# A change to a kernel

A Trainium2 kernel in Tile for eight cores. Each change is traced through the code before it is run; then its result is given, and at the end why.

## The inputs

From the reference program:

~~~python
kernel_name = 'mk_conv_attn_hybrid_d2_conv_nhwc768_r4_7e7bc7'
~~~

The reference program's inputs, by name, type and shape, before any split over the cores:

~~~text
x: bfloat16 [8, 32, 32, 192]
L0_conv_qkv_w: bfloat16 [192, 576]
L0_conv_qkv_b: bfloat16 [576]
L0_conv_proj_w: bfloat16 [192, 192]
L0_conv_proj_b: bfloat16 [192]
L0_conv_rel_pos_h: bfloat16 [63, 16]
L0_conv_rel_pos_w: bfloat16 [63, 16]
L1_attn_Wq: bfloat16 [192, 192]
L1_attn_bq: bfloat16 [192]
L1_attn_Wk: bfloat16 [192, 192]
L1_attn_bk: bfloat16 [192]
L1_attn_Wv: bfloat16 [192, 192]
L1_attn_bv: bfloat16 [192]
L1_ffn_W1: bfloat16 [16, 192, 192]
L1_ffn_b1: bfloat16 [16, 192]
L1_ffn_W2: bfloat16 [16, 192, 192]
L1_ffn_b2: bfloat16 [16, 192]
L1_ffn_Wg: bfloat16 [16, 192]
L1_ffn_bg: bfloat16 [16]
~~~

## The kernel

This version passes the check below.

~~~python
import ml_dtypes
import numpy as np
from contextlib import ExitStack
import concourse.bass as bass
from concourse import mybir
from concourse.kernels.custom_comms.mesh import tile_mesh_allgather_device
BF = mybir.dt.bfloat16
F32 = mybir.dt.float32
U32 = mybir.dt.uint32
ACTF = mybir.ActivationFunctionType
OP = mybir.AluOpType
def input_shard_spec():
    return {"x": (("core_a", "core_b", "hbm"), None, None, None)}
def consts_np():
    c = {}
    c["ident"] = np.eye(128)
    oha = np.zeros((128, 8, 128))
    for kt in range(8):
        for q in range(128):
            m = (q % 4) * 4 + kt % 4
            for j in range(4):
                oha[32 * j + 16 + m, kt, q] = 1.0
    c["oha"] = oha.reshape(128, 1024)
    ohb = np.zeros((128, 128))
    for q in range(128):
        for j in range(4):
            ohb[32 * j + q // 4, q] = 1.0
    c["ohb"] = ohb
    ea = np.zeros((63, 8, 4, 2, 16))
    for tt in range(8):
        for cc in range(4):
            for hf in range(2):
                for m in range(16):
                    qw, kw = 8 * cc + tt, 4 * hf + m % 4 + 8 * (m // 4)
                    ea[qw - kw + 31, tt, cc, hf, m] = 1.0
    c["ea"] = ea.reshape(63, 1024)
    eb = np.zeros((63, 32, 32))
    for qh in range(32):
        for kh in range(32):
            eb[qh - kh + 31, qh, kh] = 1.0
    c["eb"] = eb.reshape(63, 1024)
    sel = np.zeros((16, 16, 128))
    for e in range(16):
        sel[e, e, :] = 1.0
    c["sel"] = sel.reshape(16, 16 * 128)
    ch = np.arange(192)
    gm = (ch[:, None] // 6 == ch[None, :] // 6) / 6.0
    return c, gm
GROUP = [list(range(8))]
def kernel(tc, ins, outs):
    nc = tc.nc
    V, S, G, T, SY = nc.vector, nc.scalar, nc.gpsimd, nc.tensor, nc.sync
    cnp, gmat = consts_np()
    x = ins["x"]
    out = outs[0]
    with ExitStack() as es:
        cp = es.enter_context(tc.sbuf_pool(name="const", bufs=1))
        big = es.enter_context(tc.sbuf_pool(name="big", bufs=1))
        wk = es.enter_context(tc.sbuf_pool(name="work", bufs=2))
        pp = es.enter_context(tc.sbuf_pool(name="pp", bufs=5))
        up = es.enter_context(tc.psum_pool(name="up", bufs=1))
        mp = es.enter_context(tc.psum_pool(name="mp", bufs=2))
        dp = es.enter_context(tc.tile_pool(name="dp", bufs=1, space=bass.MemoryType.DRAM))
        def sb(name, shape, dt=BF, tag=None):
            return big.tile(shape, dt, name=name, tag=tag or name)
        def m32(name="m"):
            return mp.tile([128, 512], F32, tag="m", name=name)
        def m16(name="mb"):
            return mp.tile([128, 1024], BF, tag="m", name=name)
        ses = es.enter_context(ExitStack())
        scp = ses.enter_context(tc.psum_pool(name="scp", bufs=1))
        es.enter_context(tc.manual_schedule(engines={mybir.EngineType.PE}))
        xsb = sb("xsb", [128, 8, 192])
        xv = x[0].rearrange("h w c -> (h w) c").rearrange("(p t) c -> p t c", p=128)
        def const(name, shape):
            arr = cnp[name].astype(ml_dtypes.bfloat16)
            d = nc.inline_tensor(arr, name="c_" + name)
            t = cp.tile(shape, BF, name="k_" + name)
            return d, t
        ident_d, ident = const("ident", [128, 128])
        SY.dma_start(out=ident[:], in_=ident_d[:])
        SY.dma_start(out=xsb[:, 0:4, :], in_=xv[:, 0:4, :])
        S.dma_start(out=xsb[:, 4:8, :], in_=xv[:, 4:8, :])
        relw = sb("relw", [63, 4, 32])
        relh = sb("relh", [63, 4, 32])
        V.memset(relw[:].rearrange("p a b -> p (a b)").bitcast(U32), 0)
        V.memset(relh[:].rearrange("p a b -> p (a b)").bitcast(U32), 0)
        S.dma_start(out=relw[:, :, 0:16], in_=ins["L0_conv_rel_pos_w"][:, :].unsqueeze(1).to_broadcast([63, 4, 16]))
        S.dma_start(out=relh[:, :, 0:16], in_=ins["L0_conv_rel_pos_h"][:, :].unsqueeze(1).to_broadcast([63, 4, 16]))
        eab = sb("eab", [63, 2048], tag="hx")
        ea, eb = eab[:, 0:1024], eab[:, 1024:2048]
        for nm, t in (("ea", ea), ("eb", eb)):
            SY.dma_start(out=t, in_=nc.inline_tensor(cnp[nm].astype(ml_dtypes.bfloat16), name="c_" + nm)[:])
        w1A = sb("w1A", [128, 576])
        w1B = sb("w1B", [65, 576])
        SY.dma_start(out=w1A[:], in_=ins["L0_conv_qkv_w"][0:128, :])
        SY.dma_start(out=w1B[0:64, :], in_=ins["L0_conv_qkv_w"][128:192, :])
        SY.dma_start(out=w1B[64:65, :], in_=ins["L0_conv_qkv_b"][:].unsqueeze(0))
        gm_d = nc.inline_tensor(gmat.astype(np.float32), name="c_gm")
        gmA = cp.tile([128, 192], F32, name="gmA")
        gmB = cp.tile([64, 192], F32, name="gmB")
        SY.dma_start(out=gmA[:], in_=gm_d[0:128, :])
        SY.dma_start(out=gmB[:], in_=gm_d[128:192, :])
        oha_d, oha = const("oha", [128, 1024])
        SY.dma_start(out=oha[:], in_=oha_d[:])
        ohb_d, ohb = const("ohb", [128, 128])
        SY.dma_start(out=ohb[:], in_=ohb_d[:])
        eps5 = cp.tile([128, 1], F32, name="eps5")
        V.memset(eps5[:], 1e-5)
        wtmp = cp.tile([128, 1], F32, name="wtmp")
        S.preload_act_table_set("natural_log_exp_and_others")
        S.activation(wtmp[:], eps5[:], ACTF.Exp)
        ZZ = sb("ZZ", [128, 12288], tag="Z")
        ZA = ZZ[:, 0:8192].rearrange("p (a b c d e) -> p a b c d e", a=8, b=4, c=2, d=4)
        ZB = ZZ[:, 8192:12288].rearrange("p (a b c) -> p a b c", a=32, b=4)
        V.memset(ZZ[:, 8192:12288].bitcast(U32), 0)
        V.memset(ZZ[:, 0:4096].bitcast(U32), 0)
        def pad_alloc(name):
            pa = sb(name + "pA", [128, 3, 4, 32])
            pb = sb(name + "pB", [65, 3, 4, 32])
            G.memset(pa[:].rearrange("p g j c -> p (g j c)").bitcast(U32), 0)
            G.memset(pb[:].rearrange("p g j c -> p (g j c)").bitcast(U32), 0)
            return pa, pb
        def pad_fill(p, a, b, off):
            G.tensor_copy(p[0][:, :, :, 0:16], a[:, off:off + 192].rearrange("p (g j c) -> p g j c", g=3, j=4))
            G.tensor_copy(p[1][:, :, :, 0:16], b[:, off:off + 192].rearrange("p (g j c) -> p g j c", g=3, j=4))
        xnA = sb("xnA", [128, 1024])
        xnB = sb("xnB", [65, 1024])
        G.memset(xnB[64:65, :], 1.0)
        mhalf = cp.tile([128, 8], F32, name="mhalf")
        G.memset(mhalf[:], -0.5)
        wq = pad_alloc("wq")
        wk_ = pad_alloc("wk")
        pad_fill(wk_, w1A, w1B, 192)
        pad_fill(wq, w1A, w1B, 0)
        G.memset(ZZ[:, 4096:8192].bitcast(U32), 0)
        KV = sb("KV", [128, 6144], tag="X1")
        Va1 = KV[:, 0:3072].rearrange("p (a b c) -> p a b c", a=8, b=12)
        Ka = KV[:, 3072:6144].rearrange("p (a b) -> p a b", a=3)
        G.memset(Va1, 1.0)
        oTA = sb("oTA", [128, 512])
        oTB = sb("oTB", [65, 512])
        G.memset(oTB[64:65, :], 1.0)
        Va2 = sb("Va2", [128, 8, 12, 32])
        G.memset(Va2[:], 1.0)
        ones1 = cp.tile([1, 128], BF, name="ones1")
        G.memset(ones1[:], 1.0)
        px = scp.tile([128, 1536], F32, tag="sc3", name="px")
        xTA = px[:, 0:512].bitcast(BF)
        xTB = px[:, 512:1024].bitcast(BF)
        for tt in range(8):
            T.transpose(xTA[:, tt * 128:(tt + 1) * 128], xsb[:, tt, 0:128], ident[:])
        for tt in range(8):
            T.transpose(xTB[0:64, tt * 128:(tt + 1) * 128], xsb[:, tt, 128:192], ident[:])
        def fill_rel():
            zc = sb("zc", [128, 2048], tag="X2")
            mh = scp.tile([128, 1024], F32, tag="sc2", name="mh")
            mz = [m32("mz") for _ in range(2)]
            for h in range(2):
                T.matmul(mh[:, h * 512:h * 512 + 512], lhsT=relh[:].rearrange("p a b -> p (a b)"), rhs=eb[:, h * 512:h * 512 + 512], start=True, stop=True)
            for h in range(2):
                T.matmul(mz[h][:], lhsT=relw[:].rearrange("p a b -> p (a b)"), rhs=ea[:, h * 512:h * 512 + 512], start=True, stop=True)
            S.copy(zc[:, 1024:2048], mh[:])
            for h in range(2):
                S.copy(zc[:, h * 512:h * 512 + 512], mz[h][:])
            za = ZA.rearrange("p a b c d e -> p (a b c) d e")
            for j in range(4):
                r = slice(32 * j, 32 * j + 32)
                eng = (S.copy if j % 2 else V.tensor_copy)
                eng(ZB[r, :, j, :], zc[r, 1024:2048].rearrange("p (a m) -> p a m", m=32))
            for j in range(4):
                r = slice(32 * j, 32 * j + 32)
                eng = (S.copy if j % 2 else V.tensor_copy)
                eng(za[r, :, j, 16:32], zc[r, 0:1024].rearrange("p (a m) -> p a m", m=16))
        fill_rel()
        stA = wk.tile([128, 2, 6], F32, tag="gst", name="gstA")
        stB = wk.tile([128, 2, 6], F32, tag="gst", name="gstB")
        gs = wk.tile([128, 4], F32, tag="gs", name="gs")
        for h in range(2):
            V.bn_stats(stA[:, h, :], xTA[:, h * 512:h * 512 + 512])
        mvA = wk.tile([128, 2], F32, tag="gmv", name="mvA")
        V.bn_aggr(mvA[:], stA[:])
        for h in range(2):
            V.bn_stats(stB[0:64, h, :], xTB[0:64, h * 512:h * 512 + 512])
        mvB = wk.tile([128, 2], F32, tag="gmv", name="mvB")
        V.bn_aggr(mvB[0:64, :], stB[0:64])
        V.tensor_copy(gs[0:64, 2:3], mvB[0:64, 0:1])
        V.scalar_tensor_tensor(gs[0:64, 3:4], mvB[0:64, 0:1], mvB[0:64, 0:1], mvB[0:64, 1:2], OP.mult, OP.add)
        V.tensor_copy(gs[:, 0:1], mvA[:, 0:1])
        V.scalar_tensor_tensor(gs[:, 1:2], mvA[:, 0:1], mvA[:, 0:1], mvA[:, 1:2], OP.mult, OP.add)
        gps = up.tile([128, 512], F32, tag="u", name="gps")
        T.matmul(gps[:, 0:2], lhsT=gmA[:, 0:128], rhs=gs[:, 0:2], start=True, stop=False)
        T.matmul(gps[:, 0:2], lhsT=gmB[:, 0:128], rhs=gs[0:64, 2:4], start=False, stop=True)
        T.matmul(gps[0:64, 4:6], lhsT=gmA[:, 128:192], rhs=gs[:, 0:2], start=True, stop=False)
        T.matmul(gps[0:64, 4:6], lhsT=gmB[:, 128:192], rhs=gs[0:64, 2:4], start=False, stop=True)
        def norm_coef(n, ps, nm):
            g = wk.tile([128, 2], F32, tag="ngg", name="ngg" + nm)
            V.tensor_copy(g[0:n, :], ps)
            var = wk.tile([128, 1], F32, tag="ngv", name="ngv" + nm)
            V.scalar_tensor_tensor(var[0:n, :], g[0:n, 0:1], g[0:n, 0:1], g[0:n, 1:2], OP.mult, OP.subtract)
            lv = wk.tile([128, 1], F32, tag="ngl", name="ngl" + nm)
            S.activation(lv[0:n, :], var[0:n, :], ACTF.Ln, scale=-1.0, bias=eps5[0:n, :])
            rs = wk.tile([128, 1], F32, tag="ngr", name="ngr" + nm)
            S.activation(rs[0:n, :], lv[0:n, :], ACTF.Exp, scale=-0.5)
            nb = wk.tile([128, 1], F32, tag="ngb", name="ngb" + nm)
            V.scalar_tensor_tensor(nb[0:n, :], g[0:n, 0:1], -1.0, rs[0:n, :], OP.mult, OP.mult)
            return rs, nb
        wm = scp.tile([128, 1024], F32, tag="sc2", name="wm")
        def keep_warm(n, dst=None):
            d = wm if dst is None else dst
            for i in range(n):
                T.matmul(d[:, 0:512], lhsT=ident[:], rhs=w1A[:, 0:512], start=True, stop=True)
        keep_warm(12)
        rsA, nbA = norm_coef(128, gps[:, 0:2], "A")
        rsB, nbB = norm_coef(64, gps[0:64, 4:6], "B")
        for h in range(2):
            c = slice(h * 512, h * 512 + 512)
            V.tensor_scalar(xnA[:, c], xTA[:, c], rsA[:], nbA[:], OP.mult, OP.add)
            S.activation(xnB[0:64, c], xTB[0:64, c], ACTF.Identity, scale=rsB[0:64, :], bias=nbB[0:64, :])
        Qa = [[sb("Qa%d%d" % (a, b), [128, 3, 512], tag="Q%d%d" % (a, b)) for b in range(2)] for a in range(2)]
        RW = sb("RW", [128, 3, 1024])
        def proj_T(dst_ps, w, g, sA_, sB_, blk):
            c = slice(blk * 512, blk * 512 + 512)
            T.matmul(dst_ps, lhsT=w[0][:, g].rearrange("p j c -> p (j c)"), rhs=sA_[:, c], start=True, stop=False)
            T.matmul(dst_ps, lhsT=w[1][:, g].rearrange("p j c -> p (j c)"), rhs=sB_[:, c], start=False, stop=True)
        def k1(g, blk):
            ps = m32("k1ps")
            proj_T(ps[:], wk_, g, xnA, xnB, blk)
            c = slice(blk * 512, blk * 512 + 512)
            V.tensor_tensor(Ka[:, g, c], ps[:], oha[:, c], OP.add)
        def q1_parts(g, blk, first=False):
            st = {}
            c = slice(blk * 512, blk * 512 + 512)
            ev = S.copy if first else V.tensor_copy
            def p0():
                ps = m32("q1ps")
                proj_T(ps[:], wq, g, xnA, xnB, blk)
                st["q"] = wk.tile([128, 512], BF, tag="qT", name="qT")
                ev(st["q"][:], ps[:])
            def pa(a):
                qT = st["q"]
                ra = m32("ra")
                for tl in range(4):
                    for cc in range(4):
                        lw = ZA[:, blk * 4 + tl, cc, a].rearrange("p j m -> p (j m)")
                        rq = qT[:, tl * 128:(tl + 1) * 128].rearrange("p (h c) -> p c h", c=4)[:, cc, :]
                        ro = ra[:, tl * 128:(tl + 1) * 128].rearrange("p (h c) -> p c h", c=4)[:, cc, :]
                        T.matmul(ro, lhsT=lw, rhs=rq, start=True, stop=True)
                if not first:
                    keep_warm(1, m32("kw"))
                V.scalar_tensor_tensor(Qa[a][blk][:, g, :], qT[:], 0.25, ra[:], OP.mult, OP.add)
            def pb():
                qT = st["q"]
                rb = m32("rb")
                for qh in range(32):
                    rq = qT[:].rearrange("p (t q) -> p t q", t=4)[:, :, 4 * qh:4 * qh + 4]
                    ro = rb[:].rearrange("p (t q) -> p t q", t=4)[:, :, 4 * qh:4 * qh + 4]
                    T.matmul(ro, lhsT=ZB[:, qh].rearrange("p j m -> p (j m)"), rhs=rq, start=True, stop=True)
                ev(RW[:, g, c], rb[:])
            return [p0, pb, lambda: pa(0), lambda: pa(1)]
        def vproj(dst, sA_, sB_, wvA, wvB, t0):
            ps = m32("vps")
            for u in range(2):
                c = slice((t0 + u) * 128, (t0 + u) * 128 + 128)
                o = ps[:, u * 192:u * 192 + 192]
                T.matmul(o, lhsT=sA_[:, c], rhs=wvA, start=True, stop=False)
                T.matmul(o, lhsT=sB_[:, c], rhs=wvB, start=False, stop=True)
            V.tensor_copy(dst[:, t0:t0 + 2, :, 0:16], ps[:, 0:384].rearrange("p (t h c) -> p t h c", t=2, h=12))
        U_all = {}
        done = set()
        class Stream:
            def __init__(self):
                self.kind = {}
                self.cur = None
                self.pool = scp
                self.seq = [("sc2", 2, False), ("sc3", 3, True)]
                self.dense = False
                self.warm = (1, 1)
                self.hist = []
                self.ready = []
            def start(self, seq):
                self.flush()
                self.seq = seq
                self.warm = (2, 0)
            def bank(self, u):
                tag, w, _ = self.seq[0]
                if self.cur is None:
                    self.cur = self.pool.tile([128, w * 512], F32, tag=tag, name="sct")
                    self.pt = pp.tile([128, w * 512], BF, tag="P%d" % w, name="P")
                    self.units = []
                b = len(self.units)
                self.units.append((u, self.cur[:, b * 512:b * 512 + 512], self.pt[:, b * 512:b * 512 + 512]))
                if len(self.units) == w:
                    self.flush()
            def flush(self):
                if self.cur is None:
                    return
                w = len(self.units) * 512
                scores, scale, _ = self.kind[self.units[0][0][2]]
                if not self.seq[0][2]:
                    keep_warm(self.warm[1 if self.dense else 0], self.cur)
                scores(self.units)
                S.activation(self.pt[:, 0:w], self.cur[:, 0:w], ACTF.Exp, scale=scale)
                self.hist.append(self.units)
                self.cur = None
                end = self.seq[0][2]
                self.seq = self.seq[1:] + self.seq[:1]
                if end:
                    bgd.run_urgent()
                    if bgd.two:
                        bgd.light()
                        self.emit_av(2)
                        self.dense = bgd.heavy() > 0
                    else:
                        n = bgd.begin()
                        bgd.run(n // 2)
                        self.emit_av(2)
                        bgd.run(n - n // 2)
            def emit_av(self, keep):
                while len(self.hist) > keep:
                    self.ready += self.hist.pop(0)
                while len(self.ready) >= 4 or (keep == 0 and self.ready):
                    k = self.ready[0][0][2]
                    b = [u for u in self.ready[:4] if u[0][2] == k]
                    self.kind[k][2](b)
                    self.ready = self.ready[len(b):]
            def drain(self):
                self.flush()
                self.emit_av(0)
                bgd.run_urgent()
        class Background:
            def __init__(self):
                self.q = []
                self.credit = 0.0
                self.rate = 0.0
                self.urgent = []
                self.two = False
                self.L, self.D = [], []
                self.dr = 0.0
            def light(self):
                for _ in range(2 if len(self.L) > 7 else 1):
                    if self.L and isinstance(self.L[0], tuple):
                        if self.L[0] not in done:
                            return
                        self.L.pop(0)
                    if self.L:
                        self.L.pop(0)()
            def heavy(self):
                self.credit = min(self.credit + self.dr, 2.0)
                n = 0
                while self.D and self.credit >= 1.0:
                    if isinstance(self.D[0], tuple):
                        if self.D[0] not in done:
                            return n
                        self.D.pop(0)
                        continue
                    self.D.pop(0)()
                    self.credit -= 1.0
                    n += 1
                return n
            def block(self, L, D):
                self.L += L
                self.D += D
                self.dr = len(self.D) / 6.0
            def run_urgent(self):
                u, self.urgent = self.urgent, []
                for f in u:
                    f()
            def add(self, fns, n):
                self.q += list(fns)
                self.rate = len(self.q) / float(max(n, 1))
            def begin(self):
                if not self.q:
                    self.credit = 0.0
                    return 0
                self.credit = min(self.credit + self.rate, 8.0)
                n = min(int(self.credit), 3)
                self.credit -= n
                return n
            def run(self, n):
                while self.q and n > 0:
                    if isinstance(self.q[0], tuple):
                        if self.q[0] not in done:
                            return
                        self.q.pop(0)
                        continue
                    self.q.pop(0)()
                    n -= 1
            def flush(self):
                self.run_urgent()
                for l in (self.L, self.D):
                    while l:
                        f = l.pop(0)
                        if not isinstance(f, tuple):
                            f()
                while self.q:
                    f = self.q.pop(0)
                    if not isinstance(f, tuple):
                        f()
        bgd = Background()
        rcall = sb("rcall", [128, 192], F32)
        def norm_o(g, n, U, O, rc, key):
            nt = n // 128
            ub = wk.tile([128, 512], BF, tag="ub", name="ub")
            V.tensor_copy(ub[:, 0:n], U[:, 0:n])
            def rest():
                tp = m16("utp")
                for tl in range(nt):
                    T.transpose(tp[:, tl * 128:(tl + 1) * 128], ub[:, tl * 128:(tl + 1) * 128], ident[:])
                tv = tp[:, 0:n].rearrange("p (t j c) -> p t j c", t=nt, j=4)
                r4 = rc.rearrange("p (t j o) -> p t j o", t=nt, j=4)
                V.reciprocal(r4, tv[:, :, :, 16:17])
                V.tensor_tensor(O[:, 0:nt, g * 64:(g + 1) * 64].rearrange("p t (j c) -> p t j c", j=4),
                                tv[:, :, :, 0:16], r4.to_broadcast([128, nt, 4, 16]), OP.mult)
                done.add(key)
            bgd.urgent.append(rest)
        FIRST = [(0, 0), (0, 1), (0, 2), (1, 0)]
        def make_av(kind, Va, blocks, Os, rc0):
            U = {}
            st = {"k": 0}
            def av(units):
                for i in range(max(len(u[0][1]) for u in units)):
                    for (u, _, p) in units:
                        j, segs, _k = u
                        if i >= len(segs):
                            continue
                        blk, g, kt = segs[i]
                        off, n = blocks[blk]
                        key = (blk, g)
                        shared = kind == 2 and key in FIRST
                        if key not in U:
                            if kind == 2:
                                if "t" not in st:
                                    st["t"] = up.tile([128, 512], F32, tag="u", name="U2")
                                h = st["k"] % 4
                                st["k"] += 1
                                U[key] = [st["t"][:, h * 128:h * 128 + 128], 0]
                            else:
                                U[key] = [up.tile([128, 512], F32, tag="u", name="U"), 0]
                        ent = U[key]
                        T.matmul(ent[0][32 * j:32 * j + 32, 0:n], lhsT=Va[:, kt, 4 * g + j, :], rhs=p[:, i * n:(i + 1) * n],
                                 start=(kt == 0 and (not shared or key == FIRST[0])), stop=(kt == 7 and (not shared or key == FIRST[-1])))
                        ent[1] += 1
                        if ent[1] == 32 and (not shared or key == FIRST[-1]):
                            for k2 in (FIRST if shared else [key]):
                                b2, gg = k2
                                c = rc0 + (blocks[b2][0] // 128) * 12 + gg * 4 * (n // 128)
                                norm_o(gg, n, U[k2][0], Os[b2], rcall[:, c:c + 4 * (n // 128)], (kind, b2, gg))
                                del U[k2]
            return av
        t1 = sb("t1", [128, 8, 192], F32)
        def layernorm(t, tts, dst):
            n = len(tts)
            mv = wk.tile([128, 4, 2], F32, tag="lmv", name="lmv")
            for i, tt in enumerate(tts):
                st = wk.tile([128, 6], F32, tag="lst", name="lst")
                V.bn_stats(st[:], t[:, tt, :])
                V.bn_aggr(mv[:, i, :], st[:])
            ve = wk.tile([128, 4], F32, tag="lve", name="lve")
            V.tensor_scalar(ve[:, 0:n], mv[:, 0:n, 1], 1e-5, None, OP.add)
            rs = wk.tile([128, 4], F32, tag="lrs", name="lrs")
            G.tensor_tensor(rs[:, 0:n], ve[:, 0:n], mhalf[:, 0:n], OP.pow)
            nb = wk.tile([128, 4], F32, tag="lnb", name="lnb")
            V.scalar_tensor_tensor(nb[:, 0:n], mv[:, 0:n, 0], -1.0, rs[:, 0:n], OP.mult, OP.mult)
            for i, tt in enumerate(tts):
                V.tensor_scalar(dst(i), t[:, tt, :], rs[:, i:i + 1], nb[:, i:i + 1], OP.mult, OP.add)
        def to_T(src, dA, dB, co, nt):
            tp = m16("ttp")
            n = nt * 128
            for tl in range(nt):
                T.transpose(tp[:, tl * 128:(tl + 1) * 128], src(tl)[:, 0:128], ident[:])
            for tl in range(nt):
                T.transpose(tp[0:64, 512 + tl * 128:512 + (tl + 1) * 128], src(tl)[:, 128:192], ident[:])
            c = slice(co, co + n)
            V.tensor_copy(dA[:, c], tp[:, 0:n])
            V.tensor_copy(dB[0:64, c], tp[0:64, 512:512 + n])
        W = {}
        tn = {}
        def post1_parts(blk, O):
            st = {}
            off, n = blocks1[blk]
            nt = n // 128
            t0 = off // 128
            def proj(tp):
                ps = m32("pjp")
                for u in range(2):
                    tl = tp * 2 + u
                    c = slice(tl * 128, tl * 128 + 128)
                    o = ps[:, u * 192:u * 192 + 192]
                    T.matmul(o, lhsT=oTA[:, c], rhs=W["pw"][0][:], start=True, stop=False)
                    T.matmul(o, lhsT=oTB[:, c], rhs=W["pw"][1][:], start=False, stop=True)
                tt = t0 + tp * 2
                V.tensor_tensor(t1[:, tt:tt + 2, :].rearrange("p a b -> p (a b)"), ps[:, 0:384],
                                xsb[:, tt:tt + 2, :].rearrange("p a b -> p (a b)"), OP.add)
            def ln():
                st["tn"] = wk.tile([128, 4, 192], BF, tag="tn", name="tn")
                layernorm(t1, [t0 + i for i in range(nt)], lambda i: st["tn"][:, i, :])
            def fin():
                if blk == 0:
                    tn["A"] = sb("tnA", [128, 1024], tag="xnA")
                    tn["B"] = sb("tnB", [65, 1024], tag="xnB")
                    G.memset(tn["B"][64:65, :], 1.0)
                to_T(lambda tl: st["tn"][:, tl, :], tn["A"], tn["B"], off, nt)
            return ([lambda: to_T(lambda tl: O[:, tl, :], oTA, oTB, 0, nt), lambda: None] + [lambda tp=tp: proj(tp) for tp in range(nt // 2)]
                    + [ln, lambda: None, lambda: None, fin, lambda: None])
        Q2, K2 = {}, {}
        def qk2_parts(blk):
            off, n = blocks1[blk]
            half = off // 512
            def one(g, which):
                if half not in Q2:
                    Q2[half] = sb("Q2_%d" % half, [128, 3, 512], tag="Q0%d" % (half * 2))
                    K2[half] = sb("K2_%d" % half, [128, 3, 512], tag="Q1%d" % (half * 2))
                w, d = (W["k2"], K2) if which == "k" else (W["q2"], Q2)
                ps = m32("qk2")
                c = slice(off, off + n)
                T.matmul(ps[:, 0:n], lhsT=w[0][:, g].rearrange("p j c -> p (j c)"), rhs=tn["A"][:, c], start=True, stop=False)
                T.matmul(ps[:, 0:n], lhsT=w[1][:, g].rearrange("p j c -> p (j c)"), rhs=tn["B"][:, c], start=False, stop=True)
                V.tensor_copy(d[half][:, g, off % 512:off % 512 + n], ps[:, 0:n])
            r = []
            for g in range(3):
                r.append(lambda g=g: one(g, "k"))
                r.append(lambda g=g: one(g, "q"))
                if g == 0:
                    for tp in range(n // 256):
                        r.append(lambda tp=tp: vproj(Va2, tn["A"], tn["B"], W["v2"][0][:], W["v2"][1][:], off // 128 + tp * 2))
            return r
        blocks1 = {0: (0, 512), 1: (512, 256), 2: (768, 256)}
        def scores1(units):
            for i in range(max(len(u[0][1]) for u in units)):
                for pas in range(2):
                    for (u, o, _) in units:
                        j, segs, _k = u
                        if i >= len(segs):
                            continue
                        blk, g, kt = segs[i]
                        off, n = blocks1[blk]
                        r = slice(32 * j, 32 * j + 32)
                        oo = o[:, i * n:(i + 1) * n]
                        if pas == 0:
                            T.matmul(oo, lhsT=Ka[r, g, kt * 128:kt * 128 + 128],
                                     rhs=Qa[kt // 4][off // 512][r, g, off % 512:off % 512 + n], start=True, stop=False)
                        else:
                            T.matmul(oo, lhsT=ohb[r, :], rhs=RW[r, g, off:off + n], start=False, stop=True)
        O1 = {b: sb("O1_%d" % b, [128, n // 128, 192]) for b, (_, n) in blocks1.items()}
        sm = Stream()
        sm.kind[1] = (scores1, 1.0, make_av(1, Va1, blocks1, O1, 0))
        k1(0, 0)
        keep_warm(3)
        for f in q1_parts(0, 0, True):
            f()
            keep_warm(3)
        def wload(name, wap, bap):
            a = sb(name + "A", [128, 192])
            b = sb(name + "B", [65, 192])
            SY.dma_start(out=a[:], in_=wap[0:128, :])
            SY.dma_start(out=b[0:64, :], in_=wap[128:192, :])
            SY.dma_start(out=b[64:65, :], in_=bap[:].unsqueeze(0))
            return a, b
        def load_w(n):
            if n[-1] == "1":
                ab = sb(n + "s", [128, 24, 192], tag="X2")
            else:
                ab = sb(n + "s", [128, 12288], tag="Z")[:, 0:4608].rearrange("p (a b) -> p a b", a=24)
            a, b = ab[:, 0:16, :], ab[:, 16:24, :]
            SY.dma_start(out=a, in_=ins[n][:, 0:128, :].rearrange("e h d -> h e d"))
            for hf in range(2):
                SY.dma_start(out=b[64 * hf:64 * hf + 64, :, :], in_=ins[n][8 * hf:8 * hf + 8, 128:192, :].rearrange("e h d -> h e d"))
            return a, b
        def loads2():
            W["pw"] = wload("pw", ins["L0_conv_proj_w"], ins["L0_conv_proj_b"])
            W["q2s"] = wload("q2", ins["L1_attn_Wq"], ins["L1_attn_bq"])
            W["k2s"] = wload("k2", ins["L1_attn_Wk"], ins["L1_attn_bk"])
            W["v2"] = wload("v2", ins["L1_attn_Wv"], ins["L1_attn_bv"])
            W["wg"] = sb("wgs", [16, 192])
            SY.dma_start(out=W["wg"][:], in_=ins["L1_ffn_Wg"][:, :])
            W["1s"] = load_w("L1_ffn_W1")
            for n in ("b1", "b2"):
                W[n] = sb(n + "s", [16, 192])
                SY.dma_start(out=W[n][:], in_=ins["L1_ffn_" + n][:, :])
            W["bg"] = sb("bgs", [1, 16])
            SY.dma_start(out=W["bg"][:], in_=ins["L1_ffn_bg"][:].unsqueeze(0))
            io_d = nc.inline_tensor(np.tile(np.arange(16, dtype=np.float32), (128, 1)), name="c_iota")
            W["iota"] = cp.tile([128, 16], F32, name="iota16")
            SY.dma_start(out=W["iota"][:], in_=io_d[:])
            W["q2"] = pad_alloc("wq2")
            W["k2"] = pad_alloc("wk2")
            pad_fill(W["q2"], W["q2s"][0], W["q2s"][1], 0)
            pad_fill(W["k2"], W["k2s"][0], W["k2s"][1], 0)
        loads2()
        W1p = sb("W1p", [128, 24, 192])
        W2p = sb("W2p", [128, 24, 192])
        def wt_parts(key, name, dst):
            def get():
                return W[key]
            def pA(i0):
                ps = m16("wtp")
                fa = get()[0].rearrange("p e d -> p (e d)")
                for u in range(4):
                    T.transpose(ps[:, u * 128:u * 128 + 128], fa[:, (i0 + u) * 128:(i0 + u + 1) * 128], ident[:])
                V.tensor_copy(dst[:, i0:i0 + 4, 0:128], ps[:, 0:512].rearrange("p (a b) -> p a b", a=4))
            def pB(i0):
                ps = m16("wtp")
                fb = get()[1].rearrange("p e d -> p (e d)")
                for u in range(4):
                    T.transpose(ps[:, u * 128:u * 128 + 128], fb[:, (i0 + u) * 128:(i0 + u + 1) * 128], ident[:])
                V.tensor_copy(dst[:].rearrange("p (hf i) c -> p i hf c", hf=2)[:, i0:i0 + 4, :, 128:192],
                              ps[:, 0:512].rearrange("p (i hf c) -> p i hf c", i=4, hf=2))
            return [lambda i0=i0: pA(i0) for i0 in range(0, 24, 4)] + [lambda i0=i0: pB(i0) for i0 in range(0, 12, 4)]
        wgA = sb("wgA", [128, 16])
        wgB = sb("wgB", [128, 16])
        def wg_trans():
            ps = m16("wgp")
            T.transpose(ps[:, 0:16], W["wg"][:, 0:128], ident[0:16, 0:16])
            T.transpose(ps[:, 16:32], W["wg"][:, 64:192], ident[0:16, 0:16])
            V.tensor_copy(wgA[:], ps[:, 0:16])
            V.tensor_copy(wgB[:], ps[:, 16:32])
        wvA, wvB = w1A[:, 384:576], w1B[:, 384:576]
        vp = [lambda t0=t0: vproj(Va1, xnA, xnB, wvA, wvB, t0) for t0 in (0, 2, 4, 6)]
        wt1 = wt_parts("1s", "L1_ffn_W1", W1p)
        wt2 = wt_parts("2s", "L1_ffn_W2", W2p)
        nop = lambda: None
        qa, qb = q1_parts(1, 0), q1_parts(2, 0)
        qc, qd, qe = q1_parts(0, 1), q1_parts(1, 1), q1_parts(2, 1)
        prep = {
            (0, 0): [vp[0], lambda: k1(0, 1), vp[1], qa[0], vp[2], qa[1], vp[3], qa[2], lambda: k1(1, 0), qa[3], lambda: k1(1, 1)],
            (0, 1): [qb[0], lambda: k1(2, 0), qb[1], qb[2], lambda: k1(2, 1), qb[3]],
            (0, 2): [qc[0], qd[0], qc[1], qc[2], qd[1], qc[3], qd[2], qd[3]],
        }
        late = [qe[0], nop] + qe[1:] + [(1, 0, 2)] + post1_parts(0, O1[0]) + qk2_parts(0) + [lambda: W.__setitem__("2s", load_w("L1_ffn_W2"))] + [(1, 1, 2)] + post1_parts(1, O1[1]) + qk2_parts(1)
        for blk in range(3):
            n = blocks1[blk][1]
            m = 512 // n
            if blk == 1:
                bgd.add(late, 18)
            for g in range(3):
                if blk == 0:
                    bgd.add(prep[(blk, g)], 6)
                for k0 in range(0, 8, m):
                    for j in range(4):
                        sm.bank((j, [(blk, g, kt) for kt in range(k0, k0 + m)], 1))
        blocks2 = {b: (128 * b, 128) for b in range(8)}
        def scores2(units):
            for i in range(max(len(u[0][1]) for u in units)):
                for (u, o, _) in units:
                    j, segs, _k = u
                    if i >= len(segs):
                        continue
                    blk, g, kt = segs[i]
                    off, n = blocks2[blk]
                    r = slice(32 * j, 32 * j + 32)
                    k4 = (kt % 4) * 128
                    T.matmul(o[:, i * n:(i + 1) * n], lhsT=K2[kt // 4][r, g, k4:k4 + 128],
                             rhs=Q2[off // 512][r, g, off % 512:off % 512 + n], start=True, stop=True)
        O2 = {b: sb("O2_%d" % b, [128, n // 128, 192]) for b, (_, n) in blocks2.items()}
        sm.kind[2] = (scores2, float(1.0 / np.sqrt(192.0)), make_av(2, Va2, blocks2, O2, 96))
        sm.flush()
        sm.flush()
        ses.close()
        scp = es.enter_context(tc.psum_pool(name="scp2", bufs=1))
        sm.pool = scp
        moe_t = scp.tile([128, 512], F32, tag="moe", name="moe_t")
        sm.start([("sA", 2, False), ("sB", 2, True)])
        moe_ps = moe_t
        res = sb("res", [128, 8, 192], tag="res")
        every = sb("every", [128, 8, 1536], tag="Z")
        hpre = sb("hpre", [128, 8, 192])
        hx = sb("hx", [128, 8, 256], tag="hx")
        W["sel"] = sb("sel", [16, 16, 128], tag="RW")
        sel_d = nc.inline_tensor(cnp["sel"].astype(ml_dtypes.bfloat16), name="c_sel")
        SY.dma_start(out=W["sel"][:].rearrange("a b c -> a (b c)"), in_=sel_d[:])
        xslot = {}
        def ffn(tt, last=False):
            st = {}
            def trans3(src):
                tp = m16("t3")
                for s, c0 in enumerate((0, 128, 64)):
                    T.transpose(tp[:, s * 128:(s + 1) * 128], src[:, c0:c0 + 128], ident[:])
                Sx = wk.tile([128, 3, 128], BF, tag="Sx", name="Sx")
                V.tensor_copy(Sx[:].rearrange("p a b -> p (a b)"), tp[:, 0:384])
                return Sx
            def mask_mult(tg):
                Sx, M = st["S"], st["M"]
                mT = sb("mT", [128, 8, 3, 128], tag=tg)
                Mv = M[:].rearrange("p (m two) t -> p m two t", two=2)
                def mul(r, s, par):
                    k = r.stop - r.start
                    V.tensor_tensor(mT[r, :, s, :], Sx[r, s, :].unsqueeze(1).to_broadcast([k, 8, 128]), Mv[r, :, par, :], OP.mult)
                mul(slice(0, 128), 0, 0)
                mul(slice(0, 64), 1, 0)
                mul(slice(64, 128), 1, 1)
                mul(slice(0, 128), 2, 1)
                st["mT"] = mT
            def moe(k0, k1_, Wp, bs):
                mT = st["mT"]
                o = moe_ps[:, 0:192]
                for k in range(k0, k1_):
                    T.matmul(o, lhsT=mT[:, k // 3, k % 3, :], rhs=Wp[:, k, :], start=(k == 0), stop=False)
                if k1_ == 24:
                    T.matmul(o, lhsT=st["maskT"][:], rhs=bs[:], start=False, stop=True)
            def load_M():
                M = wk.tile([128, 16, 128], BF, tag="M", name="M", bufs=3)
                d = st["md"]
                ts = d.tensor if hasattr(d, "tensor") else d
                SY.dma_start(out=M[:], in_=bass.AP(ts, d.offset, [[0, 128], [128, 16], [1, 128]]))
                st["M"] = M
            def a0d():
                V.tensor_tensor(t1[:, tt, :], t1[:, tt, :], O2[tt][:, 0, :], OP.add)
                tx = wk.tile([128, 256], BF, tag="tnx", name="tnx")
                layernorm(t1, [tt], lambda i: tx[:, 0:192])
                V.tensor_copy(tx[:, 192:256], tx[:, 0:64])
                st["tx"] = tx
            def a0p():
                st["S"] = trans3(st["tx"])
            def a1a():
                Sx = st["S"]
                lp = m32("lg")
                o = lp[:, 0:16]
                T.matmul(o, lhsT=Sx[:, 0, :], rhs=wgA[:], start=True, stop=False)
                T.matmul(o, lhsT=Sx[64:128, 2, :], rhs=wgB[64:128, :], start=False, stop=False)
                T.matmul(o, lhsT=ones1[:], rhs=W["bg"][:], start=False, stop=True)
                lg = wk.tile([128, 16], F32, tag="lgs", name="lgs")
                V.tensor_copy(lg[:], o)
                mk = wk.tile([128, 16], BF, tag="mk", name="mk")
                mx = wk.tile([128, 8], F32, tag="mx", name="mx")
                ix = wk.tile([128, 8], U32, tag="ix", name="ix")
                V.max_with_indices(mx[:], ix[:], lg[:])
                xf = wk.tile([128, 1], F32, tag="xf", name="xf")
                V.tensor_copy(xf[:], ix[:, 0:1])
                V.tensor_scalar(mk[:], W["iota"][:], xf[:], None, OP.is_equal)
                st["mk"] = mk
            def a1b():
                mtp = m16("mtp")
                T.transpose(mtp[0:16, 0:128], st["mk"][:], ident[:])
                maskT = wk.tile([16, 128], BF, tag="maskT%d" % tt, name="maskT", bufs=1)
                V.tensor_copy(maskT[:], mtp[0:16, 0:128])
                st["maskT"] = maskT
                if last:
                    M = wk.tile([128, 16, 128], BF, tag="M", name="M", bufs=3)
                    for h in range(2):
                        mb = scp.tile([128, 1024], F32, tag="sA", name="mb")
                        for e in range(8):
                            T.matmul(mb[:, e * 128:(e + 1) * 128], lhsT=W["sel"][:, h * 8 + e, :], rhs=maskT[:], start=True, stop=True)
                        S.copy(M[:, h * 8:h * 8 + 8, :].rearrange("p e t -> p (e t)"), mb[:])
                    st["M"] = M
                else:
                    d = dp.tile([16, 128], BF, tag="md%d" % tt, name="md%d" % tt)
                    SY.dma_start(out=d[:], in_=maskT[:])
                    st["md"] = d[:]
                    load_M()
            def m1(k0):
                moe(k0, k0 + 6, W1p, W["b1"])
                if k0 == 18:
                    if last:
                        S.activation(hx[:, tt, 0:192], moe_ps[:, 0:192], ACTF.Gelu)
                    else:
                        V.tensor_copy(hpre[:, tt, :], moe_ps[:, 0:192])
            def b0():
                G.tensor_copy(hx[:, tt, 192:256], hx[:, tt, 0:64])
                st["S"] = trans3(hx[:, tt, :])
            def dense(f):
                f.dense = True
                return f
            def m2(k0):
                moe(k0, k0 + 6, W2p, W["b2"])
                if k0 == 18:
                    V.tensor_tensor(res[:, tt, :], moe_ps[:, 0:192], t1[:, tt, :], OP.add)
            return {"a0d": a0d, "a0p": a0p, "a1a": a1a, "a1b": a1b, "ld": (load_M if not last else nop),
                    "x1": lambda: mask_mult("X1"), "m1": [dense(lambda k0=k0: m1(k0)) for k0 in (0, 6, 12, 18)],
                    "b0": b0, "x2": lambda: mask_mult("X2"), "m2": [dense(lambda k0=k0: m2(k0)) for k0 in (0, 6, 12, 18)]}
        def gelu(t0, t1_):
            S.activation(hx[:, t0:t1_, 0:192], hpre[:, t0:t1_, :], ACTF.Gelu)
        ov = out[:, :, :, :].rearrange("r h w c -> r (h w c)").rearrange("r (p f) -> p r f", p=128)
        def gather(t0, t1_):
            c = slice(t0 * 192, t1_ * 192)
            tile_mesh_allgather_device(tc, every[:, :, c], res[:, t0:t1_, :].rearrange("p t c -> p (t c)"), "R p f -> S p R f",
                                       replica_groups=GROUP)
            SY.dma_start(out=ov[:, :, c], in_=every[:, :, c])
        def merge(*ls):
            r = []
            n = max(len(l) for l in ls)
            for i in range(n):
                for l in ls:
                    if i < len(l):
                        r.append(l[i])
            return r
        def banks(segs):
            for k0 in range(0, len(segs), 4):
                for j in range(4):
                    sm.bank((j, segs[k0:k0 + 4], 2))
        def pairs(first, k0, k1_):
            return [(b, g, kt) for (b, g) in first for kt in range(k0, k1_)]
        F = {t: ffn(t, t == 7) for t in range(8)}
        def mark(f, key):
            def g():
                f()
                done.add(key)
            return g
        bgd.add([(1, 2, 2)] + post1_parts(2, O1[2]) + qk2_parts(2), 6)
        banks(pairs(FIRST[:2], 0, 4) + pairs(FIRST[:2], 4, 6))
        banks(pairs(FIRST[2:], 0, 4) + pairs(FIRST[2:], 4, 6))
        bgd.flush()
        bgd.add([wg_trans] + wt1 + wt2, 7)
        banks(pairs(FIRST, 6, 8))
        for g in (1, 2):
            if g == 2:
                bgd.flush()
                bgd.two = True
                sm.warm = (2, 0)
                f = F[0]
                bgd.block([(2, 0, 2), f["a0d"], f["a0p"], f["a1a"], f["a1b"]], [])
            banks(pairs([(1, g)], 0, 8))
        for b in range(2, 8):
            p, t = F[b - 1], F[b - 2]
            c = b - 4
            L = [mark(t["x1"], ("x1", b - 2)), (2, b - 1, 2), p["a0d"]]
            if b in (4, 6):
                L = [lambda c=c: gelu(c, c + 2)] + L
            if c >= 0:
                L.append(lambda c=c: (F[c]["ld"](), F[c]["b0"]()))
            L += [p["a0p"], p["a1a"], p["a1b"]]
            if c >= 0:
                L.append(mark(F[c]["x2"], ("x2", c)))
            D = [("x2", c - 1)] + F[c - 1]["m2"] if c >= 1 else []
            D += [("x1", b - 2)] + t["m1"]
            bgd.block(L, D)
            if b == 7:
                bgd.L.append(lambda: gather(0, 2))
            for g in range(3):
                banks(pairs([(b, g)], 0, 8))
        sm.drain()
        bgd.flush()
        f7, f6 = F[7], F[6]
        f7["a0d"]()
        f6["x1"]()
        gelu(4, 6)
        for f in F[3]["m2"]:
            f()
        f7["a0p"]()
        f7["a1a"]()
        for f in f6["m1"]:
            f()
        f7["a1b"]()
        F[4]["ld"]()
        F[4]["b0"]()
        f7["x1"]()
        for f in f7["m1"]:
            f()
        gelu(6, 7)
        F[4]["x2"]()
        for f in F[4]["m2"]:
            f()
        gather(2, 5)
        f7["b0"]()
        f7["x2"]()
        for f in f7["m2"]:
            f()
        for t in (5, 6):
            F[t]["ld"]()
            F[t]["b0"]()
            F[t]["x2"]()
            for f in F[t]["m2"]:
                f()
        gather(5, 8)
~~~

## The check

Each version is built for the chip and then run in the instruction-level simulator with its race detector on. The run must end, and the outputs must be finite and agree with the reference within bounds. A version can fail by a data race, a semaphore race, a deadlock, NaN or inf, wrong values, a read of memory that it has not written, or a refusal by the build. The simulator fills memory that was never written with NaN and refuses most reads of bytes that still belong to an earlier tile. Tile gives a tile its slot at its first write; tiles of one tag take their slots in the order in which the code first writes them, while other ready work may be reordered; a deadlock over slots is found when the kernel is built.

## Change 1, to the kernel above

~~~diff
--- before.py
+++ after.py
@@ -306,6 +306,7 @@
                 end = self.seq[0][2]
                 self.seq = self.seq[1:] + self.seq[:1]
                 if end:
+                    bgd.per += 1
                     bgd.run_urgent()
                     if bgd.two:
                         bgd.light()
@@ -335,6 +336,8 @@
                 self.rate = 0.0
                 self.urgent = []
                 self.two = False
+                self.per = 0
+                self.at = {}
                 self.L, self.D = [], []
                 self.dr = 0.0
             def light(self):
@@ -350,7 +353,8 @@
                 n = 0
                 while self.D and self.credit >= 1.0:
                     if isinstance(self.D[0], tuple):
-                        if self.D[0] not in done:
+                        k, lag = self.D[0]
+                        if k not in self.at or self.per < self.at[k] + lag:
                             return n
                         self.D.pop(0)
                         continue
@@ -361,7 +365,7 @@
             def block(self, L, D):
                 self.L += L
                 self.D += D
-                self.dr = len(self.D) / 6.0
+                self.dr = max(len(self.D) / 6.0, 1.0)
             def run_urgent(self):
                 u, self.urgent = self.urgent, []
                 for f in u:
@@ -794,39 +798,40 @@
         def mark(f, key):
             def g():
                 f()
-                done.add(key)
+                bgd.at[key] = bgd.per
             return g
         bgd.add([(1, 2, 2)] + post1_parts(2, O1[2]) + qk2_parts(2), 6)
         banks(pairs(FIRST[:2], 0, 4) + pairs(FIRST[:2], 4, 6))
         banks(pairs(FIRST[2:], 0, 4) + pairs(FIRST[2:], 4, 6))
         bgd.flush()
-        bgd.add([wg_trans] + wt1 + wt2, 7)
+        bgd.two = True
+        sm.warm = (2, 0)
+        bgd.block([wg_trans], [(f, 0) if isinstance(f, tuple) else f for f in wt1 + wt2])
         banks(pairs(FIRST, 6, 8))
-        for g in (1, 2):
-            if g == 2:
-                bgd.flush()
-                bgd.two = True
-                sm.warm = (2, 0)
-                f = F[0]
-                bgd.block([(2, 0, 2), f["a0d"], f["a0p"], f["a1a"], f["a1b"]], [])
-            banks(pairs([(1, g)], 0, 8))
-        for b in range(2, 8):
-            p, t = F[b - 1], F[b - 2]
+        for b in range(1, 8):
+            p = F[b - 1]
             c = b - 4
-            L = [mark(t["x1"], ("x1", b - 2)), (2, b - 1, 2), p["a0d"]]
+            L, D = [(2, b - 1, 2), p["a0d"]], []
             if b in (4, 6):
-                L = [lambda c=c: gelu(c, c + 2)] + L
+                L = [lambda c=c: (gelu(c, c + 2), F[c]["ld"]())] + L
+            elif c >= 0:
+                L = [F[c]["ld"]] + L
+            if b >= 2:
+                L.append(F[b - 2]["x1"])
             if c >= 0:
-                L.append(lambda c=c: (F[c]["ld"](), F[c]["b0"]()))
-            L += [p["a0p"], p["a1a"], p["a1b"]]
+                L.append(F[c]["b0"])
+            L += [p["a0p"], p["a1a"]]
             if c >= 0:
                 L.append(mark(F[c]["x2"], ("x2", c)))
-            D = [("x2", c - 1)] + F[c - 1]["m2"] if c >= 1 else []
-            D += [("x1", b - 2)] + t["m1"]
+            L.append(mark(p["a1b"], ("m", b - 1)))
+            if c >= 1:
+                D += [(("x2", c - 1), 3)] + F[c - 1]["m2"]
+            if b >= 2:
+                D += [(("m", b - 2), 6)] + F[b - 2]["m1"]
             bgd.block(L, D)
             if b == 7:
                 bgd.L.append(lambda: gather(0, 2))
-            for g in range(3):
+            for g in range(1 if b == 1 else 0, 3):
                 banks(pairs([(b, g)], 0, 8))
         sm.drain()
         bgd.flush()
~~~

### Trace

1. Hunks in order.
 - `Stream.flush` adds `bgd.per += 1` per period end; a Python counter only.
 - `Background.__init__` adds `per` and `at`.
 - `heavy` now reads a tuple as `(key, lag)` and gates on `self.per < self.at[k] + lag`, no longer on `done`.
 - `block` floors `dr` at 1.0.
 - `mark` records a period in `bgd.at`.
 - Weight transposes (`wt1 + wt2`, `W1p`, `W2p`, PSUM tag "m") move into the D queue, and `two` is set earlier.
 - The loop starts at b=1. L is reordered (`x1`, tag X1; `x2`, tag X2; `b0`, tag Sx; `ld`, tag M). `m1` is gated on `("m", b-2)` with lag 6 and `m2` on `("x2", c-1)` with lag 3. These touch `hpre`, `hx` and `moe_t`.

2. Period arithmetic. The phase-2 sequence is `[("sA", 2, False), ("sB", 2, True)]`, so four `bank` calls make one period. `banks(pairs([(b, g)], 0, 8))` has 8 segments, two groups of 4, each over four j: 8 banks, 2 periods. A block with three g is 6 periods. The FIRST 6..8 call is 8 segments: 2 periods, named R1 and R2. Block 1 runs g = 1, 2: R3..R6. Block 2 is R7..R12, block 3 R13..R18, block 4 R19..R24. Stage 1 has 192 units, a multiple of 4, so the `ready` groups of four stay aligned.

3. Order inside a period: `run_urgent`, `light`, `emit_av(2)`, `heavy`. `emit_av(2)` leaves two flushes, so a period's AV comes one period later; `norm_o` then queues `rest`, which sets `done` one period after that. Units of R2 thus set `(2, 0, 2)` at R4, before that period's `light`.

4. Weight transposes: can `m1` precede them? `wt1 + wt2` is 18 functions, and credit is capped by `min(self.credit + self.dr, 2.0)`. R1..R6 take 12, leaving 6. At block 2, D holds 6 + tuple + 4 = 11 and dr = 1.83: R7 takes 1, R8 2, R9 1, R10 2. All are out by R10, ahead of the `m1` parts in the FIFO. `W["2s"]` was set in `late`, drained by `bgd.flush()`. `wg_trans` runs at R1, before `a1a` of tile 0. This closes.

5. Light queue, blocks 1 and 2. R3 stops on `(2, 0, 2)`; R4 runs `a0d` of tile 0, R5 `a0p`, R6 `a1a`. Block 2 appends six entries to the remaining one: 7, and `len(self.L) > 7` is false, so one function per period. R7: `a1b` of tile 0, `at[("m",0)]` = 7. R8: `(2,1,2)` is done, `a0d` of tile 1. R9: `x1` of tile 0. R10 `a0p`, R11 `a1a`, R12 `a1b` of tile 1, `at[("m",1)]` = 12. L is empty.

6. Block 3. R13 stops on `(2, 2, 2)`, whose last banks were R12. R14 `a0d` of tile 2, R15 `x1` of tile 1, R16 `a0p`, R17 `a1a`, R18 `a1b`, so `at[("m",2)]` = 18. L is empty again after R18.

7. Is `st["mT"]` there when `m1` runs? `m1` of tile 0 opens at 7 + 6 = R13, and its `x1` ran at R9. `m1` of tile 1 opens at 12 + 6 = R18, and its `x1` ran at R15. Closed for these trips.

8. D in block 3. Length is 10, dr = 1.67, credit carried 2. R13: `m1` tile 0 parts 0 and 1. R14: part 2, credit 0.67. R15: credit 2, part 3, then the gate `("m",1)` needs 18 and returns. R16, R17: gate shut. R18: gate open, credit 2, so parts 0 and 1 of tile 1 only. Parts 2 and 3 remain; part 3 is the one with `k0 == 18`.

9. X1 slot: at R15 `x1` of tile 1 is emitted in `light`, before part 3 of tile 0's `m1` in `heavy` of the same period. Does it deadlock? The new `mT` write waits for that PE read. The PE work between them is AV matmuls, which do not read the new `mT`, and other ready vector work may be scheduled ahead. The next `Sx` allocation (`a0p` of tile 2) is at R16, after part 3 in PE order. No cycle here.

10. Block 4: b=4, c=0. L begins with `lambda c=c: (gelu(c, c + 2), F[c]["ld"]())`. Is `hpre[:, 0:2]` written by then? Tile 0: `V.tensor_copy(hpre[:, tt, :], moe_ps[:, 0:192])` was emitted with part 3 at R15. Tile 1: its part 3 is still in D after R18. At R19 `light` runs before `heavy`, and L is non-empty with that lambda at its head, with no tuple ahead of it. So `S.activation(hx[:, 0:2, 0:192], hpre[:, 0:2, :], ACTF.Gelu)` is emitted at R19.

11. `heavy` at R19: credit was 0 after R18, and D is 2 + tuple + 4 = 7, dr = 1.17. R19 emits part 2 of tile 1; R20 emits part 3 and the `hpre[:, 1, :]` copy. The gelu therefore precedes the only write of `hpre[:, 1, :]` by one period.

12. Can dependency tracking rescue it? Tile orders accesses by trace: gelu before the copy is write-after-read, so the copy is held behind gelu. No other line writes `hpre`: a search gives only `m1` and `gelu`. No memset covers it, and `hpre` has its own tag in a bufs=1 pool. The read is certain on every schedule.

13. Could a credit different from that traced close the gap? The cap is 2.0 and the gate opens at R18 at the earliest; four parts need at least two periods, R18 and R19. `light` at R19 comes before `heavy` at R19, so no credit value lets part 3 precede gelu.

14. Remaining places. `moe_t` is shared by `m1` and `m2`, but D is FIFO and each four-part chain is contiguous, so accumulation groups stay whole; the Trainium skill's PSUM page says a `first_mm` clears the whole bank's bits, which makes that contiguity necessary, and it holds. The X2 reuse by `x2` follows `wt1`, which drained by R10. The second gelu, `gelu(2, 4)` at b=6, has the same pattern: `m1` of tile 3 sits behind lag 6 and the `m2` chains in D, so it is suspect too. The tail's `gelu(4, 6)` comes after `bgd.flush()`, where tile 5's `m1` has been emitted.

15. Weighing. The X1 overlap closes. The certain fault is the read at R19 of `hpre[:, 1, :]`, which nothing has written; those bytes hold the simulator's NaN fill, and NaN would otherwise pass through `hx`, `m2` and `res` of tile 1. The read comes before any resulting NaN, so the forecast is a read of never-written memory, with a reported NaN as the close alternative.

Verdict before the run: it reads memory that it has not written, or goes out of bounds (chance of passing: 4 in 100).

### Result

The version read memory that it had not written, or went out of bounds.

~~~text
concourse.bass_interp.WorkerFailure: Worker process crashed during simulation: 1 (exit code 1), 2 (exit code 1), 3 (exit code 1), 4 (exit code 1), 5 (exit code 1), 6 (exit code 1), 7 (exit code 1), 8 (exit code 1)
Worker 1 raised RuntimeError: Attempt to read data for sbuf tensor hpre_2242 (id: 204) accessed memory that's partially uninitialized
(The other workers' errors are in this exception's `raised`, and on stderr.)
~~~

## Trying a fix

Steps 10 to 13 found this: the message's partly uninitialized `hpre_2242` (id 204) is `hpre`, read by `gelu(0, 2)` before tile 1's copy. The gelu needs a gate on that copy; `gelu(2, 4)` needs the same for tile 3, and both come from one line.

~~~diff
--- before.py
+++ after.py
@@ -760,4 +760,5 @@
                     else:
                         V.tensor_copy(hpre[:, tt, :], moe_ps[:, 0:192])
+                        done.add(("h", tt))
             def b0():
                 G.tensor_copy(hx[:, tt, 192:256], hx[:, tt, 0:64])
@@ -814,5 +815,5 @@
             L, D = [(2, b - 1, 2), p["a0d"]], []
             if b in (4, 6):
-                L = [lambda c=c: (gelu(c, c + 2), F[c]["ld"]())] + L
+                L = [("h", c + 1), lambda c=c: (gelu(c, c + 2), F[c]["ld"]())] + L
             elif c >= 0:
                 L = [F[c]["ld"]] + L
~~~

Tile 1's copy now falls in R20 and its gelu in R21; tile 3's copy in R33 and its gelu in R34. The gates shift later light work, but each `m1` still precedes its tile's `x2`, and `m2` of tiles 0 and 1 ends by R35, before `gather(0, 2)` in the final flush. The X1 overlap at R15 is unchanged and was already built. The remaining risk is a slot deadlock or a race in the shifted order. Chance of passing: 84 in 100.

The patched version passed the check.

The run confirms that the two gates close the read of unwritten `hpre` bytes and that no slot deadlock or race hid behind it; the patched version was not run on a chip. The patch cures the fault and keeps every lag. It gives up some light-queue progress, since work behind a shut gate waits. The gate for tile 3 was never tested alone; `gelu(4, 6)` and `gelu(6, 7)` follow their copies in program order and need none.

## Why change 1 failed

Dependency tracking follows program order: a read emitted before its only write is ordered ahead of it, never after. Before the change, `m1` of tile 1 waited only for its `x1`, the first light entry of block 3, so its four parts were emitted before block 4 began. A chip would be harmed too (not run): the program itself has the gelu read bytes no instruction has written, so tile 1 would take stale SBUF contents.

The trace in hindsight. The forecast was right for the right cause; steps 8, 10 and 11 decided it.

Step 8 holds: credit after R14 is 0.67, plus 1.67 makes 2.33, capped at 2.0; part 3 leaves 1.0, and the shut gate lets the credit climb back to 2.0 by R18.

Step 14 is right to suspect `gelu(2, 4)`: block 5 queues `m2` of tile 0 and `m1` of tile 3, and `("m", 3)` is set only in R25, because `x2` of tile 0 takes the last `light` call of block 4. Its lag 6 therefore ends in R31, where `light` would emit this gelu before `heavy` could emit any part of that `m1`. The patched version gates this gelu with `("h", 3)`.

The result settles which report comes first.

To carry over. When a gate's lag delays a producer in one queue, compare period by period with every consumer in the other queue, using the order of the queues within a period and the credit cap.
